# A change to a kernel

A Trainium2 kernel in raw Bass. Each change is traced through the code before it is run; then its result is given, and at the end why.

## The inputs

From the reference program:

~~~python
kernel_name = 'mk_audio_tower_d2_tok_audfeat768_r4_dc8526'
~~~

The reference program's inputs, by name, type and shape:

~~~text
x: float32 [16, 750, 192]
L0_tok_gamma: float32 [192]
L0_tok_beta: float32 [192]
L0_tok_w: float32 [192]
L0_tok_b: float32 [1]
L0_attn_log_lambda: float32 [192, 16]
L0_attn_Wd: float32 [192, 192]
L0_attn_bd: float32 [192]
L0_attn_WB: float32 [16, 192]
L0_attn_WC: float32 [16, 192]
L0_attn_Wout: float32 [192, 3072]
L0_attn_bout: float32 [192]
L0_ffn_gate_w: float32 [192, 16]
L0_ffn_gate_b: float32 [16]
L0_ffn_bias: float32 [16]
L0_ffn_Wu: float32 [16, 192, 128]
L0_ffn_bu: float32 [16, 128]
L0_ffn_Wg: float32 [16, 192, 128]
L0_ffn_bg: float32 [16, 128]
L0_ffn_Wd: float32 [16, 128, 192]
L0_ffn_bd: float32 [16, 192]
L0_ffn_sWu: float32 [192, 128]
L0_ffn_sbu: float32 [128]
L0_ffn_sWg: float32 [192, 128]
L0_ffn_sbg: float32 [128]
L0_ffn_sWd: float32 [128, 192]
L0_ffn_sbd: float32 [192]
L1_attn_w_qkv: float32 [576, 192]
L1_attn_b_qkv: float32 [576]
L1_attn_w_proj: float32 [192, 192]
L1_attn_b_proj: float32 [192]
L1_ffn_ln_w: float32 [192]
L1_ffn_w_router: float32 [192, 16]
L1_ffn_wi: float32 [16, 192, 768]
L1_ffn_wo: float32 [16, 768, 192]
~~~

## The kernel

This version passes the check below. Parts that the changes do not touch are left out, as marked.

~~~python
from contextlib import ExitStack
import concourse.bass as bass
from concourse import mybir
F32 = mybir.dt.float32
BF16 = mybir.dt.bfloat16
F32R = mybir.dt.float32r
I32 = mybir.dt.int32
U32 = mybir.dt.uint32
ALU = mybir.AluOpType
ACT = mybir.ActivationFunctionType
AX = mybir.AxisListType.X
NB, N_IN, D = 16, 750, 192
S = 525
# ... lines 14 to 16 left out
OFF = 512 - (S + 1) // 2
CUT = ((0, 512 - OFF), (512 - OFF, S))
# ... lines 19 to 21 left out
    def sem(name):
        mine.append(nc.alloc_semaphore(prefix + name))
        return mine[-1]
# ... lines 25 to 30 left out
    def __init__(self, eng, sem, per=0, turn=0):
        self.eng, self.sem, self.base, self.n, self.per = eng, sem, turn * per, 0, per
# ... lines 33 to 39 left out
    def wait(self, back=0):
# ... lines 41 to 52 left out
def token_selection(nc, x, gamma, beta, w, b0, score_d, h0):
    P, G = 125, N_IN // 125
    NP, RP, RS = NB // 2, 4, 2
    PER_S, PER_R = 3 + RSQRT_STEPS + 4, 3
    with ExitStack() as ctx:
        sb = lambda name, shape, dt=F32: ctx.enter_context(nc.sbuf_tensor("a_" + name, shape, dt))
        sem = semaphores(nc, ctx, "a_")
        xt = sb("xt", [P, 2 * RP, G, DS])
        prod = sb("prod", [P, 2, G * D])
        gam, bet, wr, bb = sb("gam", [P, D]), sb("bet", [P, D]), sb("wr", [P, D]), sb("bb", [P, 1])
# ... lines 63 to 71 left out
        both, over, place, base = sb("both", [P, G]), sb("over", [P, G]), sb("place", [P, G]), sb("base", [P, 1])
# ... lines 73 to 86 left out
        def _(sp):
# ... lines 88 to 95 left out
            for dst, src in ((gam, gamma), (bet, beta), (wr, w)):
                sp.dma_start(dst[:, :], src.rearrange("(a d) -> a d", a=1).broadcast_to([P, D])).then_inc(s_const, 16)
            sp.dma_start(bb[:, :], b0.rearrange("(a d) -> a d", a=1).broadcast_to([P, 1])).then_inc(s_const, 16)
            for m in range(1, RP - 1):
                rows(m)
            for m in range(NP):
# ... lines 102 to 108 left out
                sp.dma_start(srow[:, mine, :].rearrange("p q n -> p (q n)"),
                             score_d[2 * m:2 * m + 2].rearrange("(a q) n -> a (q n)", a=1).broadcast_to([P, 2 * N_IN]))\
# ... lines 111 to 138 left out
        def _(pool):
# ... lines 140 to 144 left out
            for b in range(NB):
                slot = b % (2 * RP)
                pool.wait_ge(s_dest, b + 1)
                for g in range(G):
                    pool.indirect_dma_start(h0, bass.IndirectOffsetOnAxis(ap=dest[:, slot, g:g + 1], axis=0),
# ... lines 150 to 154 left out
        def _(dve):
# ... lines 156 to 162 left out
            pre.after(v.tensor_tensor(cst[:, :], cst[:, :], bb[:, :], ALU.add))
            pre.after(v.memset(base[:, :], 0.5 * N_IN))
            def scores(m):
# ... lines 166 to 172 left out
                v.tensor_tensor(prod[:, :, :].rearrange("p q (g d) -> p (q g) d", g=G), x3,
                                gw[:, :].rearrange("p (a d) -> p a d", a=1).broadcast_to([P, 2 * G, D]), ALU.mult)\
# ... lines 175 to 227 left out
def at(turn, per, n):
    return turn * per + (CREDIT + n)
# ... lines 230 to 236 left out
    with eng.Fori(0, n // 2 - 1) as i:
        for k in range(2):
            body(i * 2 + k, i, k, 0)
    for k in range(2):
        body(n - 2 + k, n // 2 - 1, k, 1 + k)
def written_out(n, body):
# ... lines 243 to 249 stand in the diff
    HALF = [(0, H0W), (H0W, S)]
    RING = 4
    LAG = 2
    FS = 9
    GU, NG = 4, NU // 4
    FRONT_AT = {2 * s + 1: s for s in range(FS)}
    ACT_LAG, DVE_LAG = 4, 3
# ... lines 257 to 262 stand in the diff
        sem = semaphores(nc, ctx, "b_")
        ident = sb("ident", [128, 128])
        wd_n, wout_n = sb("wd_n", [KC, 2, D]), sb("wout_n", [KC, 2, D * NS])
        wb_n, wc_n = sb("wb_n", [NS, D]), sb("wc_n", [NS, D])
        w_hi = sb("w_hi", [KC, 2, NS // 2, 128])
        wdT = sb("wdT", [KC, KT, 256])
        wbcT = sb("wbcT", [KC, KT, 128])
        woutT = sb("woutT", [128, NU, D])
        ll, la, nlam = sb("ll", [128, NU]), sb("la", [128, NU]), sb("nlam", [128, NU])
        bdc = sb("bdc", [128, 2])
        bo = sb("bo", [TP, D])
        sel = sb("sel", [96, NU, 128], BF16)
        h = sb("h", [TP, 2, TT, DS])
        hb = sb("hb", [TP, 2, TT, D])
        ho = sb("ho", [TP, 2, TT, D])
        xn = sb("xn", [TP, TT, D])
        xT = sb("xT", [KC, KT, S])
        za, zr, zl = sb("za", [128, 2, H0W]), sb("zr", [128, 2, H0W]), sb("zl", [128, 2, H0W])
        delta = sb("delta", [128, 2, 2, S])
        bs = sb("bs", [96, 2, S], BF16)
# ... lines 283 to 288 stand in the diff
        pA = ps("pA", [TP, 3, 512])
        s_w, s_id0, s_id, s_wT, s_wTc, s_lam, s_pre = (sem(n) for n in (
            "s_w", "s_id0", "s_id", "s_wT", "s_wTc", "s_lam", "s_pre"))
# ... lines 292 to 299 stand in the diff
        block = ctx.enter_context(nc.Block())
        v, a = nc.vector, nc.scalar
        def batches(eng, body):
            for k in range(2):
                body(k, 0, k, k == 0, False)
            with eng.Fori(1, NB // 2 - 1) as i:
# ... lines 306 to 310 left out
        def _(sp):
            sp.dma_start(wd_n[:, :, :], wd.rearrange("(c p) d -> p c d", p=KC)).then_inc(s_w, 16)
            sp.dma_start(wout_n[:, :, :], wout.rearrange("(c p) d -> p c d", p=KC)).then_inc(s_w, 16)
            sp.dma_start(wb_n[:, :], wb).then_inc(s_w, 16)
            sp.dma_start(wc_n[:, :], wc).then_inc(s_w, 16)
            sp.dma_start(ll[:, 0:NS], loglam[0:NA, :]).then_inc(s_w, 16)
            two = loglam[NA:D, :].rearrange("e (j t) -> t e j", t=2)
            for t in range(2):
                sp.dma_start(ll[64 * t:64 * t + 64, NS:NU], two[t], allow_slow_non_contiguous=True).then_inc(s_w, 16)
                sp.dma_start(bdc[64 * t:64 * t + 64, 1:2], bd[NA:D].rearrange("(e a) -> e a", a=1)).then_inc(s_w, 16)
            sp.dma_start(bdc[:, 0:1], bd[0:NA].rearrange("(e a) -> e a", a=1)).then_inc(s_w, 16)
            sp.dma_start(bo[:, :], bout.rearrange("(a d) -> a d", a=1).broadcast_to([TP, D])).then_inc(s_w, 16)
            rows = lambda x, b: x[bass.ds(b * S, S), :].rearrange("(t p) d -> p t d", p=TP)
# ... lines 324 to 330 stand in the diff
                    if g * GU < NS:
                        src = ct_d[b, g * GU:(g + 1) * GU, :].rearrange("(a n) l -> a (n l)", a=1)
                        sp.dma_start(cb[:, g % 3, :, :].rearrange("p n l -> p (n l)"),
                                     src.broadcast_to([128, GU * S])).then_inc(s_cb[g % 3], 16)
                    else:
                        j = g * GU - NS
                        for t in range(2):
# ... lines 338 to 343 stand in the diff
                        sp.wait_ge(s["xn"], at(b, 1, 1))
                        sp.wait_ge(s["hb"], at(b, 1, 1))
                        sp.dma_start(h[:, k, :, :], rows(h0, b + 2)).then_inc(s_h[k], 16)
            def store(b, k):
                sp.wait_ge(s["fin"], at(b, 3, 3))
                sp.dma_start(rows(h1, b), ho[:, k, :, :]).then_inc(s_out[k], 16)
# ... lines 350 to 355 left out
                body(NB - 2 + k, NB // 2 - 1, k, False, k == 1, False)
            store(NB - 1, 1)
            for k in range(2):
                sp.wait_ge(s_out[k], 16 * (NB // 2))
        def cb_count(g):
            return sum(16 if q * GU < NS else 32 for q in range(g % 3, g + 1, 3))
# ... lines 362 to 368 stand in the diff
            pool.memset(wbcT[:, :, :], 0.0).then_inc(s_id0, 1)
            pool.wait_ge(s_id0, 3)
            pool.affine_select(out=ident[:, :], in_=ident[:, :], compare_op=ALU.not_equal, fill=1.0, base=0,
                               pattern=[[-1, 128]], channel_multiplier=1).then_inc(s_id, 1)
            for g in range(3):
                pool.wait_ge(s_id, 1 + 2 * g)
                m = sel[32 * g:32 * g + 32, 0:NS, :]
                pool.affine_select(out=m, in_=m, compare_op=ALU.not_equal, fill=1.0, base=0,
                                   pattern=[[-1, NS], [0, 128]], channel_multiplier=1).then_inc(s_id, 1)
                pool.wait_ge(s_id, 2 + 2 * g)
                m = sel[32 * g:32 * g + 32, NS:NU, :].rearrange("p j (t e) -> p j t e", t=2)
                pool.affine_select(out=m, in_=m, compare_op=ALU.not_equal, fill=1.0, base=0,
                                   pattern=[[-2, NS // 2], [-1, 2], [0, NH]], channel_multiplier=1).then_inc(s_id, 1)
            def biased(b, i, k, c):
                if c == 0:
                    pool.wait_ge(s_h[k], i * 16 + 16)
                    pool.wait_ge(s["fin"], at(b, 3, -3))
                n = 2 if c < 2 else 1
                ins = pool.tensor_tensor(hb[:, k, 2 * c:2 * c + n, :], h[:, k, 2 * c:2 * c + n, 0:D],
                                         bo[:, :].rearrange("p (a d) -> p a d", a=1).broadcast_to([TP, n, D]), ALU.add)
                if c == 2:
                    ins.then_inc(s["hb"], 1)
            def step_width(b, k, step):
                q, half = (step - 3) // 2, (step - 3) % 2
                lo, hi = HALF[half]
                pool.wait_ge(s["ln"], at(b, 4, step - 2))
                pool.tensor_tensor(delta[:, k, q, lo:hi], zr[:, half, 0:hi - lo], zl[:, half, 0:hi - lo], ALU.add)\
                    .then_inc(s["delta"], 1)
            def residual(b, i, k, c):
                pool.wait_ge(s["ev"], at(b, 3, c + 1))
                pool.wait_ge(s["hb"], at(b, 1, 1))
# ... lines 400 to 405 stand in the diff
                    if u % GU == 0:
                        pool.wait_ge(s_cb[g % 3], b * CB_ALL[g % 3] + cb_count(g))
                    pool.wait_ge(s["hs"], at(b, NU, u + 1))
# ... lines 409 to 414 stand in the diff
                        step_width(b + 1, 1 - k, FRONT_AT[u - DVE_LAG])
                    if u in HB_AT and not last:
                        biased(b + 1, i + k, 1 - k, HB_AT[u])
            pool.wait_ge(s_w, 16 * 11)
            for r in range(2):
                pool.wait_ge(s_id, 7 + r)
                pool.tensor_copy(w_hi[:, r, :, :].rearrange("p j (t e) -> p (j t) e", t=2),
                                 wout_n[:, r, :].rearrange("p (d n) -> p n d", n=NS)[:, :, NA:D]).then_inc(s_id, 1)
# ... lines 423 to 429 left out
        def front_act(b, i, k, step, ln_ready=None):
            n = b * 1
            a_eng = nc.scalar
            a_eng.wait_ge(s["front"], at(b, FS, step + 1))
            if step < 3:
                if step == 1:
                    dst = xT[:, :, 4 * TP:S]
                    src = pF[0:KC, 0:2 * TP].rearrange("p (c l) -> p c l", c=2)
                else:
                    dst, src = xT[:, step // 2, 0:4 * TP], pF[0:KC, 0:4 * TP]
                a_eng.activation(dst, src, ACT.Copy).then_inc(s["faR"], 1)
            elif step < 7:
                q, half = (step - 3) // 2, (step - 3) % 2
                w = HALF[half][1] - HALF[half][0]
                if step == 3:
                    a_eng.wait_ge(s["delta"], at(b, 4, 0))
                else:
                    a_eng.wait_ge(s["delta"], at(b, 4, step - 4))
                a_eng.activation(za[:, half, 0:w], pF[:, 0:w], ACT.Abs, bias=bdc[:, q:q + 1]).then_inc(s_aa, 1)
                a_eng.activation(zr[:, half, 0:w], pF[:, 0:w], ACT.Relu, bias=bdc[:, q:q + 1]).then_inc(s["faR"], 1)
                base = b * 8 + 2 * (step - 3)
                a_eng.wait_ge(s_aa, base + 1)
                a_eng.activation(za[:, half, 0:w], za[:, half, 0:w], ACT.Exp, scale=-1.0).then_inc(s_aa, 1)
                a_eng.wait_ge(s_aa, base + 2)
                a_eng.activation(zl[:, half, 0:w], za[:, half, 0:w], ACT.Ln, bias=1.0).then_inc(s["ln"], 1)
            else:
# ... lines 456 to 467 stand in the diff
                lo, hi = HALF[half]
                a_eng = nc.scalar
                a_eng.wait_ge(s["bR"], at(b, 2, half + 1))
                a_eng.activation(bs[32:64, k, lo:hi], br[32:64, 0:hi - lo], ACT.Copy)
# ... lines 472 to 477 stand in the diff
            for t in range(TT):
                ins = nc.scalar.activation(xn[:, t, :], h[:, k, t, 0:D], ACT.Identity, bias=h[:, k, t, D + 1:D + 2],
                                           scale=h[:, k, t, D:D + 1])
            ins.then_inc(s["xn"], 1)
        def out_act(b, i, k):
            a_eng = nc.scalar
            a_eng.wait_ge(s["wo"], at(b, NU, NU))
            a_eng.wait_ge(s_out[k], i * 16)
            for c in range(3):
                n = 2 if c < 2 else 1
                a_eng.activation(ho[:, k, 2 * c:2 * c + n, :], pA[:, c, 0:n * D].rearrange("p (t d) -> p t d", t=n),
                                 ACT.Copy).then_inc(s["ev"], 1)
        @block.scalar
        def _(act):
            for n in ("faR", "b1", "b2", "ln", "ae", "xn", "ev"):
# ... lines 493 to 505 left out
            def body(b, i, k, first, last):
                for u in range(NU):
                    q = 0 if u < NS else 1
                    if u == 0:
                        act.wait_ge(s["delta"], at(b, 4, 4))
                    act.wait_ge(s["hs"], at(b, NU, u + 1 - RING))
                    act.activation(ae[:, u % RING, :], delta[:, k, q, :], ACT.Exp, scale=nlam[:, u:u + 1])\
                        .then_inc(s["ae"], 1)
# ... lines 514 to 525 left out
        def front_pe(b, i, k, step):
            pe = nc.tensor
            if step == 0:
                pe.wait_ge(s["xn"], at(b, 1, 1))
            pe.wait_ge(s["faR"], at(b, FS, step))
            if step < 3:
# ... lines 532 to 535 left out
                for c, t, col in tiles:
                    ins = pe.transpose(pF[0:KC, col:col + TP], xn[:, t, c * KC:(c + 1) * KC], ident[0:TP, 0:TP])
            else:
                if step == 8:
                    pe.wait_ge(s["bR"], at(b, 2, 1))
                half = (step - 3) % 2
                lo, hi = HALF[half]
                for c in range(KT):
                    lhs = wdT[:, c, 128 * ((step - 3) // 2):][:, 0:128] if step < 7 else wbcT[:, c, :]
                    ins = pe.matmul(pF[:, 0:hi - lo], lhs, xT[:, c, lo:hi], start=(c == 0), stop=(c == KT - 1))
            ins.then_inc(s["front"], 1)
        @block.tensor
        def _(pe):
            for n in ("front", "B", "wo"):
# ... lines 550 to 552 left out
            w4 = wout_n[:, :, :].rearrange("p c (d n) -> p c n d", n=NS)
            n = 0
            for c in range(KT):
                for r in range(2):
                    ins = pe.transpose(pF[0:KC, (2 * c + r) * KC:(2 * c + r + 1) * KC], wd_n[:, r, c * KC:(c + 1) * KC],
# ... lines 558 to 560 left out
            for c in range(KT):
                pe.transpose(pF[0:KC, c * NS:(c + 1) * NS], wb_n[:, c * KC:(c + 1) * KC], ident[0:NS, 0:NS])
                ins = pe.transpose(pF[0:KC, (2 + c) * NS:(3 + c) * NS], wc_n[:, c * KC:(c + 1) * KC], ident[0:NS, 0:NS])
            ins.then_inc(s_wT, 1)
            for u in range(NU):
                pe.wait_ge(s_wTc, u + 1 if u >= 2 else 2)
                bank = pB[:, u % 2, 0:D]
                for r in range(2):
                    if u < NS:
                        src = w4[:, r, u, 0:NA]
                    else:
                        src = w_hi[:, r, u - NS, :]
                    ins = pe.transpose(bank[:, r * KC:(r + 1) * KC], src, ident[0:KC, 0:KC])
                ins.then_inc(s_wT, 1)
            pe.wait_ge(s_wTc, 2 + NU)
# ... lines 576 to 581 stand in the diff
                for lo, hi in CUT:
                    ins = pe.matmul(pB[:, u % 2, OFF + lo:OFF + hi], sel[:, u, :], bs[:, k, lo:hi], start=True, stop=True)
                ins.then_inc(s["B"], 1)
            def project(b, u):
                pe.wait_ge(s["ys"], at(b, NU, u + 1))
                for t in range(TT):
# ... lines 588 to 590 left out
                    ins = pe.matmul(into, ys[:, u % RING, t * TP:(t + 1) * TP], woutT[:, u % NU, :],
                                    start=(u == 0 and t % 2 == 0), stop=(u % NU == NU - 1), skip_group_check=True)
# ... lines 593 to 595 left out
            def body(b, i, k, first, last):
                for u in range(NU):
                    if u < NU - 2:
                        spread(b, k, u + 2)
                    elif not last:
                        spread(b + 1, 1 - k, u + 2 - NU)
# ... lines 602 to 606 left out
            for u in range(NU - LAG, NU):
                project(NB - 1, u)
        def front_dve(b, i, k, step):
            dve = nc.vector
            if step >= 7:
                half = step - 7
                lo, hi = HALF[half]
                dve.wait_ge(s["b1"], at(b, 2, half + 1))
                v.tensor_tensor(br[:, 0:hi - lo], pF[0:96, 0:hi - lo], bs[:, k, lo:hi], ALU.subtract)\
                    .then_inc(s["bR"], 1)
        def front_dve_late(b, i, k, step):
            dve = nc.vector
            if step >= 7:
                half = step - 7
                lo, hi = HALF[half]
                dve.wait_ge(s["b2"], at(b, 2, half + 1))
                v.tensor_tensor(bs[64:96, k, lo:hi], br[64:96, 0:hi - lo], b2[64:96, 0:hi - lo],
                                ALU.subtract)\
                    .then_inc(s["bs"], 1)
                dve.wait_ge(s["bs"], at(b, 2, half + 1))
        @block.vector
        def _(dve):
            for n in ("bR", "bs", "bm", "hs"):
                dve.sem_inc(s[n], CREDIT)
            dve.wait_ge(s_wT, 1)
            for c in range(KT):
                ins = v.tensor_copy(wdT[:, c, 0:D], pF[0:KC, 2 * c * KC:(2 * c + 2) * KC])
            for c in range(KT):
                ins = v.tensor_copy(wdT[:, c, D:256], pF[0:KC, 2 * c * KC + NA:(2 * c + 2) * KC])
# ... lines 636 to 638 left out
            for c in range(KT):
                for g in range(3):
                    v.tensor_copy(wbcT[:, c, 32 * g:32 * g + NS], pF[0:KC, c * NS:(c + 1) * NS])
                ins = v.tensor_copy(wbcT[:, c, 96:96 + NS], pF[0:KC, (2 + c) * NS:(3 + c) * NS])
            ins.then_inc(s_wTc, 1)
            for u in range(NU):
                dve.wait_ge(s_wT, u + 3)
                v.tensor_copy(woutT[:, u, :], pB[:, u % 2, 0:D]).then_inc(s_wTc, 1)
            dve.wait_ge(s_lam, 4)
            v.scalar_tensor_tensor(nlam[:, :], ll[:, :], -1.0, la[:, :], ALU.mult, ALU.subtract).then_inc(s_pre, 1)
            for step in range(FS):
                front_dve(0, 0, 0, step)
                front_dve_late(0, 0, 0, step)
# ... lines 652 to 667 stand in the diff
                            front_dve_late(b + 1, i + k, 1 - k, FRONT_AT[u - DVE_LAG - 1])
                        if FRONT_AT.get(u - 2, 0) >= 7:
                            front_dve(b + 1, i + k, 1 - k, FRONT_AT[u - 2])
            batches(dve, body)
def dense_experts(nc, h1, gate_w, gate_b, bias, wu, bu, wg, bg, wd, bd, swu, sbu, swg, sbg, swd, sbd, wt_d, h2):
    E, HID, G = 16, 128, 8
    EA = E + 1
    CT, NC = 4, T // (4 * TP)
    N = CT * TP
# ... lines 677 to 681 left out
    GROUPS = ((0, 5), (5, 9), (9, 13), (13, 17))
# ... lines 683 to 687 left out
    KA, KB = 128, D - 128
# ... lines 689 to 692 left out
    wd_s = [sbk(f"wd{p}", [HID, EA, D]) for p in range(2)]
    with ExitStack() as ctx:
        sem = semaphores(nc, ctx, "cw_")
# ... lines 696 to 702 left out
        def _(sp):
# ... lines 704 to 711 left out
            sp.dma_start(raw[4][:, 0:E, :], wd.rearrange("e p n -> p e n")).then_inc(s_raw[4], 16)
            sp.dma_start(raw[4][:, E, :], swd).then_inc(s_raw[4], 16)
        @block.scalar
        def _(act):
            for n in range(5):
                act.wait_ge(s_raw[n], 64 if n in (2, 3) else 32)
                act.activation(highs[n][:, :, :], raw[n][:, :, :], ACT.Copy).then_inc(s_hi, 1)
# ... lines 719 to 725 left out
    with keep, ExitStack() as ctx:
        sb = lambda name, shape, dt=F32: ctx.enter_context(nc.sbuf_tensor("c_" + name, shape, dt))
        ps = lambda name, shape: ctx.enter_context(nc.psum_tensor("c_" + name, shape, F32))
        sem = semaphores(nc, ctx, "c_")
# ... lines 730 to 737 left out
        xn = sb("xn", [TP, CT, 2 * KA])
# ... lines 739 to 749 left out
        wb = sb("wb", [HID, EA, N])
# ... lines 751 to 753 left out
        pD, pF = ps("pD", [TP, 2, 512]), ps("pF", [128, 512])
# ... lines 755 to 760 left out
        s = {n: sem("q_" + n) for n in ("stat", "xn1", "xn", "front", "xT", "lg", "lg0", "exp", "w", "wT", "ug", "gu", "su", "xh", "xl", "hi", "lo",
                                        "ac", "dn", "fin")}
# ... lines 763 to 767 left out
        def _(sp):
            row = lambda x: x.rearrange("(a d) -> a d", a=1)
            for c in range(2):
                sp.dma_start(h[:, c, :, :], tiles(h1, c)).then_inc(s_h[c], 16)
            sp.dma_start(gw_s[:, 0, :], gate_w[0:KA, :]).then_inc(s_w, 16)
            sp.dma_start(gw_s[0:KB, 1, :], gate_w[KA:D, :]).then_inc(s_w, 16)
            sp.dma_start(gb_s[:, :], row(gate_b).broadcast_to([TP, E])).then_inc(s_w, 16)
            sp.dma_start(bi_s[:, :], row(bias).broadcast_to([TP, E])).then_inc(s_w, 16)
# ... lines 776 to 778 left out
            sp.dma_start(bd_s[0:E, :], bd).then_inc(s_w, 16)
            sp.dma_start(bd_s[E:EA, :], row(sbd)).then_inc(s_w, 16)
            def weights(c, groups):
# ... lines 782 to 785 left out
                for g in groups:
                    lo, hi = GROUPS[g]
                    sp.wait_ge(s["ac"], at(c, EA, hi - EA))
                    src = wt_d[c, lo:hi, :].rearrange("(a e) n -> a (e n)", a=1)
                    sp.dma_start(wb[:, lo:hi, :].rearrange("p e n -> p (e n)"),
                                 src.broadcast_to([HID, (hi - lo) * N])).then_inc(s_wb[g], 16)
            def store(c, k):
                sp.wait_ge(s["fin"], at(c, 1, 1))
                sp.dma_start(tiles(h2, c), y[:, k, :, :]).then_inc(s_out[k], 16)
            def body(c, i, k, last):
                rows(c + 3)
                sp.wait_ge(s_out[k], i * 16)
                sp.dma_start(y[:, k, :, :], tiles(h1, c)).then_inc(s_y[k], 16)
# ... lines 799 to 801 left out
            def rows(c):
                if c < NC:
                    sp.wait_ge(s["xn1"], at(c - 2, 1, 1))
                    sp.dma_start(h[:, c % 2, :, :], tiles(h1, c)).then_inc(s_h[c % 2], 16)
# ... lines 806 to 811 left out
        def _(pool):
# ... lines 813 to 823 left out
            for n in ("lo", "xl"):
# ... lines 825 to 831 left out
            def body(c, i, k, last):
                for e in range(EA):
                    r = (e + k) % 2
                    pool.wait_ge(s["hi"], at(c, EA, e + 1))
                    pool.wait_ge(s["dn"], at(c, EA, e - 1))
                    nc.gpsimd.tensor_tensor(ap[LO][:, r, :], ac[:, r, :], ap[HI][:, r, :].bitcast(F32), ALU.subtract)\
                        .then_inc(s["lo"], 1)
# ... lines 839 to 841 left out
        def front_pe(c, i, k, step):
            pe = nc.tensor
            if step < 2:
                if step == 0:
                    pe.wait_ge(s["xn"], at(c, 1, 1))
# ... lines 847 to 849 left out
                for t in range(CT):
                    ins = pe.transpose(pF[:, t * TP:(t + 1) * TP], xn[:, t, step * KA:(step + 1) * KA],
                                       ident[0:TP, 0:TP])
            elif step == 2:
                pe.wait_ge(s["xT"], at(c, 2, 2))
                for t in range(CT):
                    for cc in range(KT):
                        ins = pe.matmul(pF[0:TP, t * E:(t + 1) * E], xT[:, k, cc, t * TP:(t + 1) * TP],
                                        gw_s[:, cc, :], start=(cc == 0), stop=(cc == KT - 1))
            elif step == 3:
                pe.wait_ge(s["w"], at(c, 1, 1))
                for t in range(CT):
                    ins = pe.transpose(pF[0:EA, t * TP:(t + 1) * TP], w[:, k, t, :], ident[0:TP, 0:TP])
            else:
                pe.wait_ge(s["wT"], at(c, 1, 1))
                pe.wait_ge(s["fin"], at(c, 1, 0))
# ... lines 866 to 868 left out
            ins.then_inc(s["front"], 1)
        @block.tensor
        def _(pe):
            for n in ("front", "ug", "dn"):
# ... lines 873 to 875 left out
            for n in range(2):
                ins = pe.transpose(pF[:, n * EA:(n + 1) * EA], bn[:, n, :], ident[0:EA, 0:EA])
# ... lines 878 to 892 left out
            def down(c, k, e):
                pe.wait_ge(s["lo"], at(c, EA, e + 1))
# ... lines 895 to 915 left out
        def front_act(c, i, k, step):
            act = nc.scalar
            if step in (0, 1):
                act.wait_ge(s["front"], at(c, FS, step + 1))
                act.activation(xT[:, k, step, :], pF[:, 0:N], ACT.Copy).then_inc(s["xT"], 1)
            elif step == 3:
                act.wait_ge(s["front"], at(c, FS, 4))
                act.activation(wT[:, :], pF[0:EA, 0:N], ACT.Copy).then_inc(s["wT"], 1)
        def x_high(c, k):
# ... lines 925 to 927 left out
            act.activation(xp[HI][:, k, :, :], xT[:, k, :, :], ACT.Copy).then_inc(s["xh"], 1)
        def normalise(c, k, t):
            act = nc.scalar
            if t == 0:
                act.wait_ge(s["stat"], at(c, 1, 1))
                act.wait_ge(s["front"], at(c, FS, -3))
            ins = act.activation(xn[:, t, 0:D], h[:, k, t, :], ACT.Identity, bias=nb_[:, t:t + 1], scale=rs[:, t:t + 1])
            if t == CT - 1:
                ins.then_inc(s["xn1"], 1)
                act.wait_ge(s["xn1"], at(c, 1, 1))
                act.activation(xn[:, :, D:2 * KA], xn[:, :, KA:D], ACT.Copy).then_inc(s["xn"], 1)
# ... lines 939 to 943 left out
        def _(act):
# ... lines 945 to 959 left out
            def body(c, i, k, last):
                for e in range(EA):
# ... lines 962 to 967 left out
                    act.activation(ap[HI][:, r, :], ac[:, r, :], ACT.Copy).then_inc(s["hi"], 1)
# ... lines 969 to 1023 left out
        def route(c, k, part, st):
# ... lines 1025 to 1027 left out
            if part == 0:
                dve.wait_ge(s["front"], at(c, FS, 3))
# ... lines 1030 to 1050 left out
            else:
                st.after(v.tensor_scalar(rk[:, :, :], rk[:, :, :], 3.5, 2.5, ALU.is_lt, ALU.mult))
                dve.wait_ge(s["front"], at(c, FS, -FS - 1))
                v.tensor_tensor(w[:, k, :, 0:E], sc[:, :, :], rk[:, :, :], ALU.mult).then_inc(s["w"], 1)
                st.end()
        def finish(c, i, k):
# ... lines 1057 to 1062 left out
            ins.then_inc(s["fin"], 1)
        @block.vector
        def _(dve):
# ... lines 1066 to 1078 left out
            def hidden(c, k, e):
# ... lines 1080 to 1085 left out
                dve.wait_ge(s["lo"], at(c, EA, e - 1))
# ... lines 1087 to 1089 left out
                v.tensor_tensor(ac[:, r, :], gate, wb[:, e, :], ALU.mult).then_inc(s["ac"], 1)
# ... lines 1091 to 1122 left out
NHD, HD, HG = 12, 16, 3
# ... lines 1124 to 1127 left out
def attention_inputs(nc, ctx0, h2, w_qkv, b_qkv, w_proj, xn_d, xt_d, v_d, qk_d, vq_d, K):
    v, a = nc.vector, nc.scalar
    with ExitStack() as ctx:
        sb = lambda name, shape, dt=F32: ctx.enter_context(nc.sbuf_tensor("d_" + name, shape, dt))
        sem = semaphores(nc, ctx, "d_")
        ps = lambda name, shape, dt=F32: ctx.enter_context(nc.psum_tensor("d_" + name, shape, dt))
        h, xn = sb("h", [TP, 2, TT, D]), sb("xn", [TP, 2, TT, D])
# ... lines 1135 to 1147 left out
        s = {n: sem("q_" + n) for n in ("stat", "xn", "max")}
# ... lines 1149 to 1152 left out
        def _(sp):
# ... lines 1154 to 1161 left out
            def store(b, k):
                sp.wait_ge(s["xn"], at(b, 1, 1))
                sp.sem_inc(s_gs, 1)
                sp.dma_start(xn_d[b], xn[:, k, :, :].rearrange("p t d -> p (t d)")).then_inc(s_out[k], 16)
# ... lines 1166 to 1195 left out
        def _(act):
            act.sem_inc(s["xn"], CREDIT)
            def body(b, i, k, last):
# ... lines 1199 to 1205 left out
                ins.then_inc(s["xn"], 1)
            two_a_turn(act, NB, body)
        @block.vector
        def _(dve):
# ... lines 1210 to 1212 left out
            def stat(b, i, k):
                st = Steps(dve, s_v, PER, b)
                dve.wait_ge(s_h[k], i * 16 + 16)
                dve.wait_ge(s["xn"], at(b, 1, -1))
# ... lines 1217 to 1220 left out
            def body(b, i, k, last):
                if last < 2:
                    stat(b + 1, i + k, 1 - k)
                dve.wait_ge(s["xn"], at(b, 1, 1))
# ... lines 1225 to 1274 left out
    for again in range(2):
        with ExitStack() as ctx:
# ... lines 1277 to 1279 left out
            ps = lambda name, shape, dt=F32: ctx.enter_context(nc.psum_tensor(pre + name, shape, dt))
# ... lines 1281 to 1440 left out
                    st0.after(v.scalar_tensor_tensor(K["cs"][:, :], K["sc"][:, 3:4], HD ** -0.5, K["sc"][:, 4:5],
                                                     ALU.mult, ALU.mult))
# ... lines 1443 to 1521 left out
        sb = lambda name, shape, dt=F32: ctx0.enter_context(nc.sbuf_tensor("k_" + name, shape, dt))
# ... lines 1523 to 1537 left out
NT = 17
ST = 20
def heads_apart(pool, sem, mask, n=1):
# ... lines 1541 to 1554 left out
def attention_heads(nc, scratch, K, b_proj, h2, h3):
    v = nc.vector
    MAXR = bass.bass_isa.ReduceOp.max
    NS_ = HG * ST
    with ExitStack() as ctx:
        sb = lambda name, shape, dt=F32: ctx.enter_context(nc.sbuf_tensor("g_" + name, shape, dt))
        sem = semaphores(nc, ctx, "g_")
        RING, NQ = 4, HG * NT
# ... lines 1563 to 1624 left out
                    pool.tensor_tensor(stt[:, k, 0, c:c + 1], raw[:, k, c:c + 1], K["cs"][:, 0:1],
                                       ALU.mult).then_inc(s["mn"], 1)
# ... lines 1627 to 1632 left out
            pe.sem_inc(s["S"], CREDIT)
# ... lines 1634 to 1652 left out
        def _(act):
            act.sem_inc(s["exp"], CREDIT)
            act.wait_ge(s_i, 4)
            cs = act.alloc_register("g_cs")
# ... lines 1657 to 1695 left out
    with ExitStack() as ctx:
        sb = lambda name, shape, dt=F32: ctx.enter_context(nc.sbuf_tensor("h_" + name, shape, dt))
        sem = semaphores(nc, ctx, "h_")
# ... lines 1699 to 1708 left out
        ln, r1 = sb("ln", [128, NB, NS_]), sb("r1", [128, NS_])
# ... lines 1710 to 1883 left out
        def _(act):
            for n in ("E", "Er"):
                act.sem_inc(s[n], CREDIT)
            cs = act.alloc_register("h_cs")
# ... lines 1888 to 1890 left out
            nc.scalar.activation(ln[:, :, :], stt[:, :, 1, :], ACT.Ln, scale=K["sc"][:, 6:7]).then_inc(s_ln, 1)
            def body(b, i, k, last):
                for n in range(TN):
                    act.wait_ge(s["S"], at(b, TN, n + 1))
                    act.wait_ge(s["P"], at(b, TN, n - 1))
                    nc.scalar.activation(ex[:, (n + k) % 2, :], pS[:, (n + k) % 2, :, :].rearrange("p t l -> p (t l)"),
                                         ACT.Exp, scale=cs).then_inc(s["E"], 1)
                    if n - 1 in REST:
# ... lines 1899 to 1901 left out
                        nc.scalar.activation(exr[:, :], pR[:, 0:W], ACT.Exp, scale=cs).then_inc(s["Er"], 1)
            two_a_turn(act, NB, body)
        @block.vector
        def _(dve):
# ... lines 1906 to 1940 left out
            v.tensor_tensor(ln[:, :, :], stt[:, :, 0, :], ln[:, :, :], ALU.subtract).then_inc(s_a, 1)
            dve.wait_ge(s_a, 1)
            v.tensor_scalar(ln[:, :, :], ln[:, :, :], K["csi"][:, 0:1], None, ALU.mult).then_inc(s_a, 1)
# ... lines 1944 to 1988 left out
    with ExitStack() as ctx:
        sb = lambda name, shape, dt=F32: ctx.enter_context(nc.sbuf_tensor("i_" + name, shape, dt))
        sem = semaphores(nc, ctx, "i_")
        o, orr = sb("o", [128, 2, HG * S]), sb("orr", [128, 2, HG * S])
        oq = sb("oq", [128, 2, HG, S], BF16)
        h, hb, y = sb("h", [TP, 2, TT, D]), sb("hb", [TP, 2, TT, D]), sb("y", [TP, 2, TT, D])
# ... lines 1995 to 2000 left out
        s = {n: sem("q_" + n) for n in ("hb", "rr", "oq", "Y", "y")}
# ... lines 2002 to 2004 left out
        def _(sp):
            sp.dma_start(bp[:, :], b_proj.rearrange("(a d) -> a d", a=1).broadcast_to([TP, D])).then_inc(s_w, 16)
            def load(b, i, k):
                sp.wait_ge(s["rr"], at(b, 1, -1))
                sp.wait_ge(s["hb"], at(b, 1, -1))
# ... lines 2010 to 2024 left out
        def _(pool):
            pool.sem_inc(s["hb"], CREDIT)
            pool.memset(mg[:, :], MAGIC).then_inc(s_m, 1)
            pool.wait_ge(s_w, 16)
            def body(b, i, k, last):
                pool.wait_ge(s_h[k], i * 16 + 16)
                pool.wait_ge(s["y"], at(b, 1, -1))
                pool.tensor_tensor(hb[:, k, :, :], h[:, k, :, :],
                                   bp[:, :].rearrange("p (a d) -> p a d", a=1).broadcast_to([TP, TT, D]),
                                   ALU.add).then_inc(s["hb"], 1)
# ... lines 2035 to 2058 left out
        def _(dve):
# ... lines 2060 to 2067 left out
            def body(b, i, k, last):
# ... lines 2069 to 2071 left out
                dve.wait_ge(s["hb"], at(b, 1, 1))
# ... lines 2073 to 2080 left out
def switch_experts(nc, h3, ln_w, w_router, wi, wo, slots, out):
    E, F, CAP = 16, 768, 64
    FT = F // 128
    NT = NB * TT
# ... lines 2085 to 2087 left out
    with ExitStack() as keep:
        sbk = lambda name, shape, dt=F32: keep.enter_context(nc.sbuf_tensor("m_" + name, shape, dt))
        ident = sbk("ident", [128, 128])
        with ExitStack() as ctx:
            sb = lambda name, shape, dt=F32: ctx.enter_context(nc.sbuf_tensor("n_" + name, shape, dt))
            ps = lambda name, shape: ctx.enter_context(nc.psum_tensor("n_" + name, shape, F32))
# ... lines 2094 to 2125 left out
            def _(sp):
# ... lines 2127 to 2129 left out
                sp.dma_start(lnw[:, :], ln_w.rearrange("(a d) -> a d", a=1).broadcast_to([TP, D])).then_inc(s_w, 16)
# ... lines 2131 to 2270 left out
            def normed(dve, c, i, k):
# ... lines 2272 to 2274 left out
                w3 = lnw[:, :].rearrange("p (a d) -> p a d", a=1).broadcast_to([TP, TT, D])
                v.tensor_tensor(nx[:, k, :, 0:D], xs[:, :, :], w3, ALU.mult).then_inc(s["nrm"], 1)
            @block.vector
            def _(dve):
# ... lines 2279 to 2286 left out
                wide = lambda x: x[:, :].rearrange("p (t a) -> p t a", a=1).broadcast_to([TP, TT, E])
                def body(c, i, k, left):
# ... lines 2289 to 2295 left out
                    st.after(v.tensor_tensor(eq[:, :, :], eq[:, :, :], desc[:, :].rearrange("p (a e) -> p a e", a=1)
                                             .broadcast_to([TP, TT, E]), ALU.mult))
# ... lines 2298 to 2330 left out
        with ExitStack() as ctx:
            sb = lambda name, shape, dt=F32: ctx.enter_context(nc.sbuf_tensor("o_" + name, shape, dt))
            ps = lambda name, shape: ctx.enter_context(nc.psum_tensor("o_" + name, shape, F32))
            sem = semaphores(nc, ctx, "o_")
            CT, CE = 2, 4
            CS = CT * 128
            CB, NTURN = 2 * CE, E // 2
            XR, AHEAD = CB, 4
# ... lines 2339 to 2341 left out
            KA, KB = 128, D - 128
# ... lines 2343 to 2365 left out
            def _(sp):
# ... lines 2367 to 2380 left out
                for r in range(1, AHEAD):
                    rows(r, r)
                weights(1)
                def body(c, i, j, last):
                    if not last or j + AHEAD < CB:
# ... lines 2386 to 2388 left out
                        rows(c + AHEAD, (j + AHEAD) % XR)
# ... lines 2390 to 2444 left out
            def _(act):
                act.sem_inc(s["xh"], CREDIT)
                act.sem_inc(s["hh"], CREDIT)
                def split_weights(e, k):
                    act.wait_ge(s_w, e * 64 + 64)
                    act.sem_inc(s_go, 1)
                    nc.scalar.activation(wi_s[HI][:, k, :], wi_r[:, 0, :], ACT.Copy)
                    nc.scalar.activation(wi_t[:, k, :], wi_r[:, 1, :], ACT.Copy)
                    nc.scalar.activation(wo_s[:, k, :, HI, :], wo_r[:, :, :], ACT.Copy).then_inc(s_wh, 1)
                def columns(c, i, j):
                    act.wait_ge(s["T"], at(c, 1, 1))
                    act.wait_ge(s["H"], at(c, 3, -3))
                    nc.scalar.activation(xT[HI][:, j % 2, :, :], pT[:, :, :], ACT.Copy).then_inc(s["xh"], 1)
# ... lines 2458 to 2538 left out
                    ins.then_inc(s["y"], 1)
                chunks(dve, body)
def trunk(nc, x, tok_gamma, tok_beta, tok_w, tok_b, ssm_lam, ssm_wd, ssm_bd, ssm_wb, ssm_wc, ssm_wout, ssm_bout,
          gate_w, gate_b, gate_bias, wu, bu, wg, bg, wd, bd, swu, sbu, swg, sbg, swd, sbd,
          w_qkv, b_qkv, w_proj, b_proj, ln_w, w_router, wi, wo, out):
    dram = lambda name, shape, dt=F32: nc.dram_tensor("dram_" + name, shape, dt, kind="Internal").ap()
# ... lines 2545 to 2551 stand in the diff
        "xn": dram("xn", (NB, TP, TT * D)), "xt": dram("xt", (NB, KC, KT * S), BF16),
        "v": dram("v", (NB, TP, TT * D)), "qk": dram("qk", (NB, 128, 6 * S), BF16),
        "vq": dram("vq", (NB, S, NHD * HP), BF16), "st": dram("st", (NB, 128, 2 * HG * ST)),
        "o": dram("o", (NB, 128, 3 * S)), "slots": dram("slots", (16 * NB * 64, SW)),
    }
    attention(nc, h2, w_qkv, b_qkv, w_proj, b_proj, scratch, h3)
# ... lines 2558 to 2582 left out
~~~

## The check

Each version is built for the chip and then run in the instruction-level simulator with its race detector on. The run must end, and the outputs must be finite and agree with the reference within bounds. A version can fail by a data race, a semaphore race, a deadlock, NaN or inf, wrong values, a read of memory that it has not written, or a refusal by the build. The simulator fills memory that was never written with NaN and refuses most reads of bytes that still belong to an earlier tile.

## Change 1, to the kernel above

~~~diff
--- before.py
+++ after.py
@@ -243,7 +243,7 @@
     for c in range(n):
         body(c, c // 2, c % 2, max(0, c - (n - 3)))
 CREDIT = 64
-def ssm(nc, h0, loglam, wd, bd, wb, wc, wout, bout, ct_d, h1):
+def ssm(nc, h0, loglam, wd, bd, wb, wc, wout, bout, ct_d, bt_d, h1):
     NS, NU, NA = 16, 24, 128
     NH = D - NA
     H0W, H1W = 263, S - 263
@@ -257,6 +257,11 @@
     HB_AT = {14: 0, 17: 1, 20: 2}
     SUM_AT = {3: 0, 5: 1, 7: 2}
     OUT_AT = 4
+    BY_POOL, AHEAD = (5, 8, 11, 14), 3
+    NP_ = len(BY_POOL)
+    NSP = NU - NP_
+    def spreads(u):
+        return u + 1 - sum(1 for x in BY_POOL if x <= u)
     with ExitStack() as ctx:
         sb = lambda name, shape, dt=F32: ctx.enter_context(nc.sbuf_tensor("b_" + name, shape, dt))
         ps = lambda name, shape: ctx.enter_context(nc.psum_tensor("b_" + name, shape, F32))
@@ -283,6 +288,7 @@
         br, b2 = sb("br", [96, H0W]), sb("b2", [96, H0W], BF16)
         cs = sb("cs", [128, 2, S])
         cb = sb("cb", [128, 3, GU, S])
+        bb, bmul = sb("bb", [128, NP_, S]), sb("bmul", [128, 2, S])
         ae, hs, ys = (sb(n, [128, RING, S]) for n in ("ae", "hs", "ys"))
         pB = ps("pB", [128, 2, 1024])
         pF = ps("pF", [128, 512])
@@ -292,8 +298,9 @@
         s_h = [sem(f"s_h{k}") for k in range(2)]
         s_cb = [sem(f"s_cb{k}") for k in range(3)]
         s_ct = [sem(f"s_ct{k}") for k in range(2)]
+        s_bb = sem("s_bb")
         s_out = [sem(f"s_out{k}") for k in range(2)]
-        names = ("xn", "front", "faR", "b1", "bR", "b2", "bs", "ln", "delta", "B", "bm", "ae", "hs", "ys",
+        names = ("xn", "front", "faR", "b1", "bR", "b2", "bs", "ln", "delta", "B", "bm", "pm", "ae", "hs", "ys",
                  "wo", "ev", "fin", "hb")
         s = {n: sem("q_" + n) for n in names}
         s_aa = sem("s_aa")
@@ -324,7 +331,7 @@
             for k in range(2):
                 sp.dma_start(h[:, k, :, :], rows(h0, k)).then_inc(s_h[k], 16)
             def body(b, i, k, first, last, load):
-                sp.wait_ge(s_ct[k], i * 32 + 32)
+                sp.wait_ge(s_ct[k], i * 64 + 64)
                 for g in range(NG):
                     n_dma = 16 if g * GU < NS else 32
                     sp.wait_ge(s["ys"], at(b, NU, (g - 2) * GU))
@@ -338,6 +345,11 @@
                             src = ct_d[b, 2 * j:2 * j + 2 * GU, :].rearrange("(n t) l -> t n l", t=2)
                             sp.dma_start(cb[64 * t:64 * t + 64, g % 3, :, :],
                                          src[t:t + 1].broadcast_to([64, GU, S])).then_inc(s_cb[g % 3], 16)
+                    if g == 0:
+                        sp.wait_ge(s["pm"], at(b, NP_, 0))
+                        rows_b = bt_d[b, BY_POOL[0]:BY_POOL[-1] + 1:BY_POOL[1] - BY_POOL[0], :]
+                        sp.dma_start(bb[:, :, :], rows_b.rearrange("(a n) l -> a n l", a=1)
+                                     .broadcast_to([128, NP_, S])).then_inc(s_bb, 16)
                     if g == 3 and not first:
                         store(b - 1, 1 - k)
                     if g == NG - 1 and load:
@@ -362,7 +374,7 @@
         CB_ALL = [cb_count(3 + q) for q in range(3)]
         @block.gpsimd
         def _(pool):
-            for n in ("ys", "hb", "delta", "fin"):
+            for n in ("ys", "hb", "delta", "fin", "pm"):
                 pool.sem_inc(s[n], CREDIT)
             pool.memset(ident[:, :], 0.0).then_inc(s_id0, 1)
             pool.memset(sel[:, :, :], 0.0).then_inc(s_id0, 1)
@@ -400,6 +412,14 @@
                 n = 2 if c < 2 else 1
                 out = ho[:, k, 2 * c:2 * c + n, :]
                 pool.tensor_tensor(out, out, hb[:, k, 2 * c:2 * c + n, :], ALU.add).then_inc(s["fin"], 1)
+            def weigh_pool(b, k, n):
+                if n == 0:
+                    pool.wait_ge(s_bb, b * 16 + 16)
+                if n < 2:
+                    pool.wait_ge(s["hs"], at(b, NU, BY_POOL[n - 2] + 1 - NU))
+                else:
+                    pool.wait_ge(s["hs"], at(b, NU, BY_POOL[n - 2] + 1))
+                pool.tensor_tensor(bmul[:, n % 2, :], delta[:, k, 0, :], bb[:, n, :], ALU.mult).then_inc(s["pm"], 1)
             def body(b, i, k, first, last):
                 for u in range(NU):
                     g = u // GU
@@ -409,6 +429,8 @@
                     pool.wait_ge(s["wo"], at(b, NU, u + 1 - RING))
                     pool.tensor_tensor(ys[:, u % RING, :], hs[:, u % RING, :], cb[:, g % 3, u % GU, :],
                                        ALU.mult).then_inc(s["ys"], 1)
+                    if u + AHEAD in BY_POOL:
+                        weigh_pool(b, k, BY_POOL.index(u + AHEAD))
                     if u in SUM_AT and not first:
                         residual(b - 1, i - 1 + k, 1 - k, SUM_AT[u])
                     if not last and 3 <= FRONT_AT.get(u - DVE_LAG, FS) < 7:
@@ -456,12 +478,11 @@
                 half = step - 7
                 lo, hi = HALF[half]
                 if half == 0:
-                    a_eng.wait_ge(s["B"], at(b, NU, -NU))
+                    a_eng.wait_ge(s["B"], at(b, NSP, -NSP))
+                    a_eng.wait_ge(s_ct[k], i * 64)
+                a_eng.activation(cs[0:96 + NS, k, lo:hi], pF[0:96 + NS, 0:hi - lo], ACT.Copy)\
+                    .then_inc(s["faR"], 1)
                 a_eng.activation(bs[:, k, lo:hi], pF[0:96, 0:hi - lo], ACT.Copy).then_inc(s["b1"], 1)
-                if half == 0:
-                    a_eng.wait_ge(s_ct[k], i * 32)
-                a_eng.activation(cs[96:96 + NS, k, lo:hi], pF[96:96 + NS, 0:hi - lo], ACT.Copy)\
-                    .then_inc(s["faR"], 1)
         def front_act_late(b, i, k, step):
             if step >= 7:
                 half = step - 7
@@ -472,6 +493,7 @@
                 a_eng.activation(b2[64:96, 0:hi - lo], br[64:96, 0:hi - lo], ACT.Copy).then_inc(s["b2"], 1)
                 a_eng.wait_ge(s["faR"], at(b, FS, step + 1))
                 a_eng.dma_start(ct_d[b, :, lo:hi], cs[96:96 + NS, k, lo:hi]).then_inc(s_ct[k], 16)
+                a_eng.dma_start(bt_d[b, :, lo:hi], cs[0:NS, k, lo:hi]).then_inc(s_ct[k], 16)
         def front_ln_act(b, i, k):
             nc.scalar.wait_ge(s_h[k], i * 16 + 16)
             nc.scalar.wait_ge(s["front"], at(b, FS, 0))
@@ -576,6 +598,8 @@
             for step in range(FS):
                 front_pe(0, 0, 0, step)
             def spread(b, k, u):
+                if u in BY_POOL:
+                    return
                 if u == 0:
                     pe.wait_ge(s["bs"], at(b, 2, 2))
                 pe.wait_ge(s["hs"], at(b, NU, u + 1 - 2))
@@ -652,16 +676,21 @@
             def weigh(b, k, u):
                 if u == 0:
                     dve.wait_ge(s["delta"], at(b, 4, 4))
-                dve.wait_ge(s["B"], at(b, NU, u + 1))
+                dve.wait_ge(s["B"], at(b, NSP, spreads(u)))
                 v.tensor_tensor(pB[:, u % 2, OFF:OFF + S], delta[:, k, 0 if u < NS else 1, :], pB[:, u % 2, OFF:OFF + S],
                                 ALU.mult).then_inc(s["bm"], 1)
             def body(b, i, k, first, last):
                 for u in range(NU):
-                    weigh(b, k, u)
+                    if u in BY_POOL:
+                        dve.wait_ge(s["pm"], at(b, NP_, BY_POOL.index(u) + 1))
+                        product = bmul[:, BY_POOL.index(u) % 2, :]
+                    else:
+                        weigh(b, k, u)
+                        dve.wait_ge(s["bm"], at(b, NSP, spreads(u)))
+                        product = pB[:, u % 2, OFF:OFF + S]
                     dve.wait_ge(s["ae"], at(b, NU, u + 1))
-                    dve.wait_ge(s["bm"], at(b, NU, u + 1))
                     dve.wait_ge(s["ys"], at(b, NU, u + 1 - RING))
-                    v.tensor_tensor_scan(hs[:, u % RING, :], ae[:, u % RING, :], pB[:, u % 2, OFF:OFF + S], 0.0,
+                    v.tensor_tensor_scan(hs[:, u % RING, :], ae[:, u % RING, :], product, 0.0,
                                          ALU.mult, ALU.add).then_inc(s["hs"], 1)
                     if not last:
                         if u - DVE_LAG - 1 in FRONT_AT:
@@ -2545,7 +2574,8 @@
     h0 = dram("h0", (T, DS))
     h1, h2, h3 = (dram(f"h{n}", (T, D)) for n in range(1, 4))
     token_selection(nc, x, tok_gamma, tok_beta, tok_w, tok_b, dram("score", (NB, N_IN)), h0)
-    ssm(nc, h0, ssm_lam, ssm_wd, ssm_bd, ssm_wb, ssm_wc, ssm_wout, ssm_bout, dram("ct", (NB, 16, S)), h1)
+    ssm(nc, h0, ssm_lam, ssm_wd, ssm_bd, ssm_wb, ssm_wc, ssm_wout, ssm_bout, dram("ct", (NB, 16, S)),
+        dram("bt", (NB, 16, S)), h1)
     dense_experts(nc, h1, gate_w, gate_b, gate_bias, wu, bu, wg, bg, wd, bd, swu, sbu, swg, sbg, swd, sbd,
                   dram("wt", (T // (4 * TP), 17, 4 * TP)), h2)
     scratch = {
~~~

### Trace

1. Hunks in diff order.
- `ssm` gains `bt_d`. `BY_POOL = (5, 8, 11, 14)`, `AHEAD = 3`, `NP_ = 4`, `NSP = 20`, and `spreads(u)` are new.
- New SBUF `bb` [128, 4, 525] and `bmul` [128, 2, 525], both fp32. New semaphores `s_bb` and `pm`.
- SP waits `s_ct[k]` for 64 per turn, and at `g == 0` loads `bb` from `bt_d`.
- Pool credits `pm`, defines `weigh_pool`, and calls it when `u + AHEAD in BY_POOL`.
- ACT, steps 7 and 8: the `cs` copy becomes 112 rows and moves before the `bs` copy, carrying `faR`. The `B` wait uses `NSP`. A second DMA writes `bt_d`.
- PE: `spread` returns for `BY_POOL`.
- DVE: waits on `B` and `bm` use `NSP`; the scan's second operand is `bmul` or `pB`.
- `trunk` allocates `bt` (16, 16, 525) in DRAM.

2. Does SBUF still fit? The growth is 4·525·4 + 2·525·4 = 12600 bytes per partition. The printed tensors (`wout_n` 24576, `woutT` 18432, `cb` 25200, the three rings 25200, and so on) come to about 182 KB with the additions, taking `DS` near 194. Its definition is not printed, but 256 would add only about 2.5 KB. The Trainium skill's SBUF page gives about 208 KiB usable, so the margin is wide. No PSUM is added.

3. `s_ct` counting. Each half issues two DMAs, `ct_d` and `bt_d`, each `.then_inc(s_ct[k], 16)`; two halves make 64. For batch b with i = b // 2, SP waits `i * 64 + 64`: 64 for batches 0 and 1, 512 for the last pair. ACT waits `i * 64` before overwriting `cs[:, k]`: 0 for batch 0, 64 for batch 2. Four DMAs share the semaphore, and the DMA page warns that intermediate values say nothing about which bytes landed. Both waits ask for the full total, and the next turn's increments follow ACT's own wait for that total. This counts correctly.

4. Moving `faR` earlier is suspicious: `faR` lets PE reuse `pF`, and the `bs` copy now reads `pF` after the instruction that raises it. Can PE overwrite `pF` under that read?
- Step 7 to step 8: PE has `if step == 8: pe.wait_ge(s["bR"], at(b, 2, 1))`. `bR` comes from the DVE subtraction after `dve.wait_ge(s["b1"], at(b, 2, half + 1))`, and `b1` is raised by the `bs` copy. Ordered.
- Step 8 to step 0 of the next batch: step 0 of batch b+2 stands at u = 1 of body b+1. PE has by then run `spread(b + 1, 1 - k, 0)` at u = 22 of body b, which waits `s["bs"], at(b, 2, 2)`. That follows `b2`, `bR` and `b1` of half 1. Unit 0 is not in `BY_POOL`, so the early return does not remove the wait. For batch 0 the initial calls of `spread` are in left-out lines, but unit 0 of batch 0 needs its spread before `front` of batch 1 can matter.
The two copies also now precede `b1`, so the DVE read of `pF` comes after both ACT reads; that removes an overlap in one bank.

5. Wider `cs` copy: rows 0 to 111 of `pF` come from a 128-row matmul on `wbcT`, which is zeroed with `pool.memset(wbcT[:, :, :], 0.0)`, so rows 16 to 31 hold zeros rather than unwritten bytes. The DMA of `cs[0:NS, ...]` follows the wait on `faR` at `step + 1`, raised by that very copy. Rows 0 to 15 are the first group of `wb` columns, one row per state. Row u therefore matches unit u, and all four units are below `NS = 16`, so channel half 0 of `delta` is right.

6. The `bb` load. The slice is 5:15:3, giving rows 5, 8, 11, 14, in `BY_POOL` order. After the split the source is [1, 4, 525], broadcast to [128, 4, 525], the destination's shape. `bt_d` was written by DMAs counted in `s_ct`, waited at the head of SP's body. Overwriting needs `pm` at b·4 + 64: 64 at b = 0 (the credit), 68 at b = 1 and 124 at b = 15, all products of the previous batch. Pool waits `b * 16 + 16`, and only one such DMA is ever outstanding.

7. Does `weigh_pool` read `delta` without a wait? Pool wrote it in `step_width` during the previous body. The call at u = 2 comes after Pool waited `hs` for batch b; scan 0 of that batch follows DVE's wait `s["delta"], at(b, 4, 4)` (unit 0 is weighed by DVE). The write is therefore complete by a semaphore chain, and program order is not relied upon. The overwrite for batch b+2 occurs a body later, after Pool has waited on scans that waited `pm`.

8. `bmul` slots. n = 0, 1, 2, 3 use slots 0, 1, 0, 1 at Pool u = 2, 5, 8, 11.
- n = 0 waits `BY_POOL[-2] + 1 - 24` = -12, scan 11 of the previous batch, the last reader of slot 0. For batch 0 the value is 52, under the credit.
- n = 1 waits -9, scan 14.
- n = 2 waits 6, scan 5; n = 3 waits 9, scan 8.
DVE waits `pm` at 1, 2, 3, 4 for units 5, 8, 11, 14. Each read follows its write. All operands are SBUF starting at partition 0, so the scan's two SBUF inputs share a quadrant and Pool touches no PSUM.

9. `B` and `bm` counts: spreads(4) = 5, spreads(6) = 6, spreads(13) = 11, spreads(23) = 20. PE raises `B` 20 times a batch in the same order, and DVE raises `bm` 20 times. ACT's `at(b, 20, -20)` covers all spreads through b-2, the former users of `bs[:, k]`. `pB` reuse still waits on the `hs` of u-2: spread 7 waits scan 5, while slot 1's last user was unit 3, already earlier in DVE order.

10. Deadlock. DVE at u = 14 needs Pool's u = 11, which sits behind `step_width` at u = 10. That needs `ln` from ACT around u = 11, whose `ae` wait is `hs` count 8. Pool at u = 11 needs `hs` 12 and `wo` 8; neither needs scan 14. At u = 2 Pool needs `bb`, issued at g = 0, whose `ys` wait is 8 before the batch and whose `pm` wait belongs to the previous batch. SP's `store` at g = 3 needs `fin` from Pool u = 7, which uses only g = 0, 1 and `bb`. No cycle closes.

11. Remaining names: `bb` becomes `b_bb`, distinct from `a_bb`; `pm` is credited by Pool, its producer. The four units multiply in fp32 without the bf16 split, so accuracy does not fall.

12. Weighing: no fault is found. The riskiest new access is the `bs` copy's read of `pF` after `faR`, closed by `pe.wait_ge(s["bR"], at(b, 2, 1))` and, across batches, by PE's `bs` wait. Remaining doubt lies in left-out waits and the builder's handling of the strided DRAM slice. The forecast is that the version will pass.

Verdict before the run: it passes the check (chance of passing: 86 in 100).

### Result

The version passed the check. It also gave the right result on a Trainium2 chip.

## Why change 1 passed

A near version failed with a data race:

~~~text
PsumBankConflict: PSUM bank conflict (core 0): DVE READ(b_pF) and the earlier Activation READ(b_pF) both use PSUM bank 4, partitions 0-31, and nothing orders them: the earlier instruction is Activation instruction #222 and engine DVE is only synchronized with Activation instructions through #221.
Prior Instruction I-2832 : ACT Activation wait:S[b_s_ct0]>=0 out=[dt.float32@b_cs_set:[[1050, 112], [1, 263]]] in=[dt.float32@b_pF_set:[[512, 112], [1, 263]], 0, 1, 0] func=ActivationFunctionType.Copy  update:S[b_q_faR]++1
[cut]
~~~

From that version to this one:

~~~diff
--- before.py
+++ after.py
@@ -480,9 +480,8 @@
                 if half == 0:
                     a_eng.wait_ge(s["B"], at(b, NSP, -NSP))
-                a_eng.activation(bs[:, k, lo:hi], pF[0:96, 0:hi - lo], ACT.Copy).then_inc(s["b1"], 1)
-                if half == 0:
                     a_eng.wait_ge(s_ct[k], i * 64)
                 a_eng.activation(cs[0:96 + NS, k, lo:hi], pF[0:96 + NS, 0:hi - lo], ACT.Copy)\
                     .then_inc(s["faR"], 1)
+                a_eng.activation(bs[:, k, lo:hi], pF[0:96, 0:hi - lo], ACT.Copy).then_inc(s["b1"], 1)
         def front_act_late(b, i, k, step):
             if step >= 7:
~~~

The likeliest break is in the ACT code for steps 7 and 8. Before the change, the `cs` copy read only `pF[96:96 + NS, ...]`, while DVE's subtraction read `pF[0:96, ...]`: one PSUM bank, but different 32-partition quadrants. The change widens the copy to `pF[0:96 + NS, ...]`, 112 partitions, so it now shares quadrants with the DVE read.

What keeps it right is order. `cs` is copied first, and the `bs` copy that follows carries `.then_inc(s["b1"], 1)`. DVE waits `dve.wait_ge(s["b1"], at(b, 2, half + 1))`, and the Trainium skill's TensorE page calls ACT strict FIFO, so `b1` covers both ACT reads.

The near version put the `bs` copy and `b1` first. Its message shows this: the prior instruction is the 112-partition Copy from `b_pF` into `b_cs` that updates `b_q_faR`, ACT #222, while DVE is synchronized only through #221, likely the `bs` copy. The rule comes from the message and the PSUM page: two engines on one bank and quadrant must be ordered, reads included.

Raising `faR` earlier is safe for step 8 because PE also waits `pe.wait_ge(s["bR"], at(b, 2, 1))`.

The trace in hindsight. The forecast was right. Step 4 decided it: the DVE read of `pF` "comes after both ACT reads". That closes the near version's fault, though step 12 ranked the `bs` copy's read after `faR` as riskiest and did not say that the widened rows create the quadrant overlap. Recounted: `s_ct` 64 and 512; `pm` 64, 68, 124; `hs` offsets -12, -9, 6, 9; `spreads` 5, 6, 11, 20. Steps 4 and 10 lean on left-out lines: the initial `spread` calls and the place of the `front_pe` and `front_act` calls. The simulator pass settles the doubt over left-out waits and the builder's handling of the strided `bt_d` slice; the separate chip run gave right results.

To carry over. When a PSUM read is widened into partitions that another engine reads in the same bank, check that the other engine's wait covers the last of the first engine's reads, not only an earlier one.
